# A change to a kernel

A Trainium2 kernel in raw Bass. Each change is traced through the code before it is run; then its result is given, and at the end why.

## The inputs

From the reference program:

~~~python
kernel_name = 'mk_audio_tower_d1_tok_audfeat256_r4_2c658f'
~~~

The reference program's inputs, by name, type and shape:

~~~text
x: float32 [128, 256, 64]
L0_tok_W: float32 [64, 64]
L0_attn_W_alpha: float32 [64, 64]
L0_attn_W_beta: float32 [64, 64]
L0_attn_W_unary: float32 [64, 64]
L0_attn_b_unary: float32 [64]
L0_attn_W_r: float32 [64, 64]
L0_ffn_W_gat: float32 [64, 16]
L0_ffn_att_src: float32 [4, 4]
L0_ffn_att_dst: float32 [4, 4]
L0_ffn_b_gat: float32 [16]
L0_ffn_ln_gamma: float32 [16]
L0_ffn_ln_beta: float32 [16]
L0_ffn_W1: float32 [4, 64, 128]
L0_ffn_b1: float32 [4, 128]
L0_ffn_W2: float32 [4, 128, 64]
L0_ffn_b2: float32 [4, 64]
L0_ffn_edge_index: int32 [2, 262144]
~~~

## The kernel

This version passes the check below. Parts that the changes do not touch are left out, as marked.

~~~python
import numpy as np
from contextlib import ExitStack
import concourse.bass as bass
from concourse import mybir
F32 = mybir.dt.float32
I32 = mybir.dt.int32
BF16 = mybir.dt.bfloat16
ALU = mybir.AluOpType
ACT = mybir.ActivationFunctionType
AX = mybir.AxisListType
def audio_tower(nc, x, tok_w, w_alpha, w_beta, w_unary, b_unary, w_r, w_gat, att_src, att_dst,
                b_gat, ln_gamma, ln_beta, w1, b1, w2, b2, edges, out):
    P = 128
    B, L, F = x.shape
    POOL = 4
    SEQ = L // POOL
    M = B * SEQ
    TILES = M // P
    E = edges.shape[1]
    W = E // P
    HALF = W // 2
    NE, _, HID = w1.shape
    HEADS = att_src.shape[0]
    HC = HEADS * NE
    ROW = HC + HEADS
    EXT = HC + 2 * HEADS
    EPS = 1e-5
    BIG = 1e30
    SRC_BITS = M.bit_length() - 1
    NODE = 1 << (2 * SRC_BITS + 2)
    FAR = 1 << (2 * SRC_BITS + 1)
    TILE_BIT = SRC_BITS + P.bit_length() - 1
    LOG_W, LOG_E = W.bit_length() - 1, E.bit_length() - 1
    STEP = 512
    HEADS_N = E // STEP
    C = 32
    HC2 = C // 2
    CHUNK = P * C
    MAX_CHUNKS = E // CHUNK
    PAD = 64
    OUTC = HEADS + HEADS + HC
    SUMS = HEADS + HC
    NS = TILES + 1
    RING = 4
    GA = 4
    FRAMES = 4
    GB = 4
    NB = TILES // GB
    GE = 8
    NG = TILES // GE
    sorted_rows = nc.dram_tensor("sorted_rows", (HEADS_N, STEP), F32).ap()
    sorted_padded = nc.dram_tensor("sorted_padded", (PAD + E + CHUNK,), F32).ap()
    table = nc.dram_tensor("table", (M, ROW), F32).ap()
    inject = nc.dram_tensor("inject", (E + M, HEADS), F32).ap()
    results = nc.dram_tensor("results", (E, OUTC), F32).ap()
    with ExitStack() as ctx:
        def sb(name, shape, dt=F32):
            return ctx.enter_context(nc.sbuf_tensor(name, shape, dt))
        def sem(name):
            return ctx.enter_context(nc.semaphore(name))
# ... lines 61 to 89 left out
        bg = sb("bg", [P, HC])
        gamma = sb("gamma", [P, HC])
        beta = sb("beta", [P, HC])
        sort = [sb("sort0", [P, W]), sb("sort1", [P, W])]
        h = sb("h", [P, TILES, F])
        xn = sb("xn", [P, TILES, F])
        xn2_t = sb("xn2_t", [F, M])
        arena = sb("arena", [P, TILES * NE * F])
        ext = sb("ext", [P, TILES, EXT])
        ends = sb("ends", [P, TILES, OUTC])
# ... lines 100 to 105 left out
        count = sb("count", [P, 2, TILES])
        has = sb("has", [P, 2, TILES])
        start_f = sb("start_f", [P, TILES])
        start_i = sb("start_i", [P, TILES], I32)
        end_i = sb("end_i", [P, TILES], I32)
        chunks_f = sb("chunks_f", [1, 1])
        chunks_i = sb("chunks_i", [1, 1], I32)
        def carve(base, at, *shape, partitions=P):
            size = int(np.prod(shape))
            ap = base[0:partitions, at:at + size]
            names = "abcd"[:len(shape)]
            if len(shape) > 1:
                ap = ap.rearrange(f"p ({' '.join(names)}) -> p {' '.join(names)}",
                                  **{n: s for n, s in zip(names[1:], shape[1:])})
            return ap, at + size
        def several(n, at, *shape, **kw):
            made = []
            for _ in range(n):
                a, at = carve(arena, at, *shape, **kw)
                made.append(a)
            return made, at
        x_t, after = several(3, 0, GB * P, partitions=F + 1)
# ... lines 128 to 140 left out
        experts = arena[:, :].rearrange("p (t e f) -> p t e f", e=NE, f=F)
# ... lines 142 to 174 left out
        clamped = sb("clamped", [P, ROW])
        at = 0
        mg, at = carve(sort[0], at, 3, TILES, HEADS)
        mtop, at = carve(sort[0], at, TILES, HEADS)
        cmp, at = carve(sort[0], at, TILES, NE)
        gate, at = carve(sort[0], at, TILES, NE)
        sc, at = carve(sort[0], at, TILES, NE)
        st2 = sb("st2", [P, 2, TILES])
        HPP = HEADS_N // P
# ... lines 184 to 195 left out
        pt = [ctx.enter_context(nc.psum_tensor(f"pt{i}", [P, 1024], F32)) for i in range(4)]
        names = """weights_in edges_in frames_in0 frames_in1 frames_in2 frames_in3 lane_ready ident_ready mask_ready
            node_ready zeros_ready prep_pe prep_act prep_dve v_chain sorted_ops turned up_done down_done
            hi_ready frames_free frames_t_done frames_t_ready logits_done logits_free shifted pool_exp
            pool_steps pool_max pooled p_chain inverse norm_mean norm_centred norm_squared norm_var norm_sd norm_scale norm_done x_t_done x_t_ready t_done t_ready
            score_done score_ready score_masked att_done att_ready attn_added ext_x_done
            ext_x_ready ext_done ext_ready hidden_done hidden_ready expert_done expert_ready
            b2_in b2_split srt_out heads_split heads_counted row_idx row_in0 row_in1 row_in2 row_in3 row_used bound_ready shift_in table_out zero_out scatter_ready scattered
            keys_in keys_free inj_in inj_free idx_a idx_b rows_a_in rows_b_in rows_a_free rows_b_free
            e_chain h_copied tail_ready tail_t state_ready carry_t exp_go exp_done res_ready res_out
            far_idx ends_idx ends_in clamped_in mg_go mg_exp f_chain var_go sd_ready gate_go gate_exp
            y_done out_done pad_out results_zero held_pe held_pool""".split()
        S = {n: sem(n) for n in names}
        def hold(eng, name, value):
            eng.wait_ge(S[name], value)
            eng.sem_inc(S["held_" + ("pe" if eng is nc.tensor else "pool")], 1)
        class Counted:
            def __init__(self, eng, s, first=0):
                self.eng, self.s, self.n = eng, s, 0
                self.first = first
            def mark(self, ins):
                ins.then_inc(self.s, 1)
                self.n += 1
            def link(self, ins):
                self.mark(ins)
                self.eng.wait_ge(self.s, self.first + self.n)
        block = ctx.enter_context(nc.Block())
        IN_ROW = LOG_W - 1
        IN_ROW_OPS = 4 * IN_ROW * (IN_ROW + 1) // 2
        def level_start(k):
            ops, cur = IN_ROW_OPS, (IN_ROW * (IN_ROW + 1) // 2) % 2
            for j in range(LOG_W, k):
                if j == LOG_W:
                    ops += 2 + 4 * (LOG_W - 1)
                    cur = (cur + 1 + LOG_W) % 2
                else:
                    ops += 4 * (j - LOG_W) + 2 + 12 + 28
                    cur = (cur + j - LOG_W - 1 + 4 + 7) % 2
            return ops, cur
        def level_down(k):
            ops, cur = level_start(k)
            return ops + 4 * (k - LOG_W) + 2 + 12, (cur + k - LOG_W - 1 + 4) % 2
        SORT_OPS, SORT_END = level_start(LOG_E + 1)
        def half(buf, i):
            return sort[buf][:, i * HALF:(i + 1) * HALF]
        def pairs(ap, s):
            return ap.rearrange("p (a t s) -> p a t s", t=2, s=s)
        MEAN_STAGE, VAR_STAGE = 36, 43
        TURN_SLOT = 1
        none = range(0)
        FIRST_SLOTS = range(0, 6)
        ATTENTION = {12: (range(6, 8), range(8, 11)), 13: (range(11, 13), range(13, 16)),
                     14: (range(16, NB + 3), none)}
        NORM_LEVEL = LOG_W + 3
        NODES = {15: (none, range(0, 5)), 16: (range(5, NG + 1), none)}
        EXPERT = {16: (none, range(0, 2)), 17: (range(2, 5), range(5, 7)), 18: (range(7, 10), range(10, 12))}
        LAST_SLOTS = range(12, NE * NG + 1)
        N_WEIGHTS = 19 + 3 * NE
        GATHERS = HC2 * 16
        slots = [S[f"row_in{i}"] for i in range(RING)]
        @block.sync
        def _(sp):
            words = edges.rearrange("t (p w) -> p t w", p=P)
            sp.dma_start(sort[0][:].bitcast(I32), words[:, 1, :]).then_inc(S["edges_in"], 16)
            sp.dma_start(sort[1][:].bitcast(I32), words[:, 0, :]).then_inc(S["edges_in"], 16)
# ... lines 261 to 311 left out
            sp.dma_start(sorted_padded[PAD:PAD + E].rearrange("(p c) -> p c", p=P), done[:])\
              .then_inc(S["srt_out"], 16)
            sp.wait_ge(S["ext_ready"], NG)
            sp.dma_start(table.rearrange("(t p) c -> p t c", p=P), ext[:, :, 0:ROW]).then_inc(S["table_out"], 16)
            sp.wait_ge(S["table_out"], 16)
            sp.dma_start(clamped[:], table[M - 1, :].partition_broadcast(P)).then_inc(S["clamped_in"], 16)
            def next_lane(cls):
                low, to = lower[:, cls, :], nxt[:, cls, :]
                sp.dma_start(to[0:112, :], low[1:113, 0:TILES]).then_inc(S["shift_in"], 16)
                sp.dma_start(to[112:P - 1, :], low[113:P, 0:TILES]).then_inc(S["shift_in"], 16)
                sp.dma_start(to[P - 1:P, :], low[0:1, 1:NS]).then_inc(S["shift_in"], 16)
# ... lines 323 to 326 left out
            def load_keys(k):
                first = PAD - 1 + k * CHUNK
                sp.dma_start(keys[:].bitcast(F32), bass.AP(tensor=sorted_padded.tensor, offset=first,
                                                           ap=[[C, P], [1, C + 1]]))\
                  .then_inc(S["keys_in"], 16)
# ... lines 332 to 347 left out
                sp.wait_ge(S["res_ready"], k + 1)
                sp.dma_start(res[bass.ds(k, 1), :, :].rearrange("a p c -> (a p) c"),
                             results_s[:].rearrange("p c o -> p (c o)")).then_inc(S["res_out"], 16)
            sp.wait_ge(S["bound_ready"], 2)
            next_lane(1)
            rows_out = out.rearrange("b s f -> (b s) f").rearrange("(t p) f -> p t f", p=P)
            for i in range(4):
                sp.wait_ge(S["y_done"], i + 1)
                q = TILES // 4
                sp.dma_start(rows_out[:, i * q:(i + 1) * q, :], h[:, i * q:(i + 1) * q, :])\
                  .then_inc(S["out_done"], 16)
            sp.wait_ge(S["out_done"], 64)
        @block.gpsimd
        def _(pool):
            g = nc.gpsimd
            g.memset(zeros[:], 0.0).then_inc(S["zeros_ready"], 1)
            g.memset(tok_w2[:], 0.0).then_inc(S["zeros_ready"], 1)
            g.iota(lane[:], pattern=[[0, 1]], base=0, channel_multiplier=1).then_inc(S["lane_ready"], 1)
# ... lines 366 to 377 left out
            CHAIN = ch.n + 3
# ... lines 379 to 389 left out
            A_OPS = 3
            with pool.Fori(0, TILES // GA // FRAMES) as k:
                for s in range(FRAMES):
# ... lines 393 to 399 left out
                    ch.link(g.tensor_tensor(fr, fr, lg, ALU.mult))
                    g.tensor_tensor(xn[:, mine, :], tr[:, :, 0], tr[:, :, 1], ALU.add).then_inc(S["pooled"], 1)
                    ch.link(g.tensor_tensor(lg[:, :, 0:2], fr[:, :, 0:2], fr[:, :, 2:4], ALU.add))
                    assert ch.n == A_OPS
                    g.tensor_tensor(h[:, mine, :], lg[:, :, 0], lg[:, :, 1], ALU.add).then_inc(S["pooled"], 1)
                    pool.wait_ge(S["pooled"], 2 * i + 2)
                    pool.sem_inc(S["frames_free"], 1)
            def over(ap):
                return ap.unsqueeze(2).broadcast_to([P, TILES, F])
            def centre(n):
                pool.wait_ge(S["norm_mean"], n)
                g.tensor_tensor(xn[:], h[:], over(stat[:, 0]), ALU.subtract).then_inc(S["norm_centred"], 1)
            def rescale(n):
                pool.wait_ge(S["norm_scale"], n)
                g.tensor_tensor(xn[:], xn[:], over(stat[:, 1]), ALU.mult).then_inc(S["norm_done"], 1)
            pool.wait_ge(S["inverse"], 2)
            g.tensor_tensor(xn[:], xn[:], square, ALU.mult).then_inc(S["inverse"], 1)
            centre(1)
            rescale(1)
# ... lines 419 to 435 left out
            def fetch(cls):
                for t in range(NS):
                    n = cls * NS + t
                    if n >= RING:
                        pool.wait_ge(S["row_used"], n - RING + 1)
                    g.indirect_dma_start(ring[n % RING], None, sorted_rows,
                                         bass.IndirectOffsetOnAxis(ap=row_i[:, cls, t:t + 1], axis=0))\
                     .then_inc(slots[n % RING], 16)
# ... lines 444 to 446 left out
            pool.wait_ge(S["zero_out"], 16 * 16)
            pool.wait_ge(S["ext_ready"], NG)
            pool.wait_ge(S["scatter_ready"], 1)
            for t in range(TILES):
                g.indirect_dma_start(inject, bass.IndirectOffsetOnAxis(ap=start_i[:, t:t + 1], axis=0),
                                     ext[:, t, ROW:EXT], None).then_inc(S["scattered"], 16)
            pool.wait_ge(S["table_out"], 16)
            chunks = pool.value_load(chunks_i[0:1, 0:1], min_val=1, max_val=MAX_CHUNKS)
# ... lines 455 to 461 left out
                    for c in range(HC2):
                        g.indirect_dma_start(rows[:, c, :], None, table,
                                             bass.IndirectOffsetOnAxis(ap=idx[:, c:c + 1], axis=0))\
                         .then_inc(S[landed], 16)
            fetch(1)
            hold(pool, "res_out", 16 * chunks + 16)
            for t in range(TILES):
                g.indirect_dma_start(ends[:, t, :], None, results,
                                     bass.IndirectOffsetOnAxis(ap=end_i[:, t:t + 1], axis=0))\
                 .then_inc(S["ends_in"], 16)
        @block.scalar
        def _(act):
            a = nc.scalar
            def copy(dst, src, **kw):
                return a.activation(dst, src, ACT.Copy, **kw)
            act.wait_ge(S["prep_pe"], 1)
            copy(w_score[:], pt[0][0:F, 0:F]).then_inc(S["prep_act"], 1)
            copy(wr_t[:], pt[0][0:F, 128:128 + F]).then_inc(S["prep_act"], 1)
            copy(wg_t[:], pt[0][0:HC, 256:256 + F]).then_inc(S["prep_act"], 1)
            act.wait_ge(S["prep_pe"], 2)
            copy(w_value[:], pt[1][0:F + 1, 0:F], scale=1.0 / SEQ).then_inc(S["prep_act"], 1)
            copy(w_ext[:, HC:EXT], pt[1][0:F, 128:128 + 2 * HEADS]).then_inc(S["prep_act"], 1)
            with act.Fori(0, TILES // GA // 2) as k:
                for s in range(2):
                    i = 2 * k + s
                    act.wait_ge(S["frames_t_done"], i + 1)
                    copy(frames_t[s].rearrange("p a b -> p (a b)"), pt[2 * s][:]).then_inc(S["frames_t_ready"], 1)
                    lg = logits[s].rearrange("p a b c -> p (a b c)")
                    act.wait_ge(S["shifted"], i + 1)
                    a.activation(lg, lg, ACT.Exp).then_inc(S["pool_exp"], 1)
            act.wait_ge(S["pooled"], 2 * (TILES // GA))
            a.activation(square, xn[:], ACT.Ln).then_inc(S["inverse"], 1)
            act.wait_ge(S["inverse"], 1)
            a.activation(square, square, ACT.Exp, scale=-1.0).then_inc(S["inverse"], 1)
            def squares(n):
                act.wait_ge(S["norm_centred"], n)
                a.activation(square, xn[:], ACT.Square).then_inc(S["norm_squared"], 1)
            def root(n):
                act.wait_ge(S["norm_var"], n)
                a.activation(stat[:, 1], stat[:, 1], ACT.Sqrt).then_inc(S["norm_sd"], 1)
            squares(1)
            root(1)
            def turned(k):
                ops, cur = level_start(k)
                for i in range(2):
                    act.wait_ge(S["sorted_ops"], ops - 2 * (1 - i))
                    copy(half(1 - cur, i), half(cur, i), scale=turn[:, k - LOG_W:k - LOG_W + 1])\
                        .then_inc(S["turned"], 1)
            def attention_slot(j):
                if j < NB:
                    act.wait_ge(S["x_t_done"], j + 1)
                    copy(x_t[j % 3][0:F, :], pt[2][0:F, 0:GB * P]).then_inc(S["x_t_ready"], 1)
                if 0 <= j - 1 < NB:
                    n = j - 1
                    act.wait_ge(S["t_done"], n + 1)
                    copy(t_t[n % 2], pt[2][0:F, 512:512 + GB * P]).then_inc(S["t_ready"], 1)
                    copy(value[n % 3].rearrange("p a b -> p (a b)"), pt[3][:, 512:512 + GB * F])\
                        .then_inc(S["t_ready"], 1)
# ... lines 520 to 531 left out
            def nodes_slot(j):
                if j == 0:
                    act.wait_ge(S["norm_done"], 2)
                    act.wait_ge(S["weights_in"], 16 * N_WEIGHTS)
                if j < NG:
                    act.wait_ge(S["ext_x_done"], j + 1)
                    copy(xn2_t[:, j * GE * P:(j + 1) * GE * P], pt[2][0:F, :]).then_inc(S["ext_x_ready"], 1)
                if j >= 1:
                    act.wait_ge(S["ext_done"], j)
                    copy(ext[:, (j - 1) * GE:j * GE, :],
                         pt[3][:, 512:512 + GE * EXT].rearrange("p (t c) -> p t c", c=EXT))\
                        .then_inc(S["ext_ready"], 1)
            def expert_slot(j):
                if j < NE * NG:
                    e = j % NE
                    act.wait_ge(S["hidden_done"], j + 1)
                    a.activation(hidden[j % 2], pt[2][:], ACT.Gelu, bias=b1_s[:, e:e + 1])\
                     .then_inc(S["hidden_ready"], 1)
                if j >= 1:
                    g, e = divmod(j - 1, NE)
                    act.wait_ge(S["expert_done"], j)
                    copy(experts[:, g * GE:(g + 1) * GE, e, :],
                         pt[3][:, 0:GE * F].rearrange("p (t f) -> p t f", f=F)).then_inc(S["expert_ready"], 1)
            def beside(k, part):
                for j in ATTENTION.get(k, (none, none))[part]:
                    attention_slot(j)
                for j in NODES.get(k, (none, none))[part]:
                    nodes_slot(j)
                for j in EXPERT.get(k, (none, none))[part]:
                    expert_slot(j)
# ... lines 562 to 592 left out
            with act.Fori(0, chunks) as k:
# ... lines 594 to 600 left out
                act.wait_ge(S["exp_go"], 3 * k + 1)
                a.activation(keep, keep, ACT.Exp).then_inc(S["exp_done"], 1)
                act.wait_ge(S["exp_go"], 3 * k + 2)
                a.activation(wgt[:, 0:HEADS, :], wgt[:, 0:HEADS, :], ACT.Exp).then_inc(S["exp_done"], 1)
                act.wait_ge(S["exp_go"], 3 * k + 3)
                a.activation(passing[:], passing[:], ACT.Exp).then_inc(S["exp_done"], 1)
                act.wait_ge(S["res_ready"], k + 1)
            act.wait_ge(S["mg_go"], 1)
            a.activation(mg, mg, ACT.Exp).then_inc(S["mg_exp"], 1)
            act.wait_ge(S["var_go"], 1)
            a.activation(st2[:, 1], st2[:, 1], ACT.Sqrt).then_inc(S["sd_ready"], 1)
            act.wait_ge(S["gate_go"], 1)
            a.activation(sc, sc, ACT.Exp).then_inc(S["gate_exp"], 1)
        @block.tensor
        def _(pe):
            t = nc.tensor
            pe.wait_ge(S["weights_in"], 160)
            pe.wait_ge(S["ident_ready"], 1)
            t.matmul(pt[0][0:F, 0:F], wa[:], wb[:], start=True, stop=True)
            t.transpose(pt[0][0:F, 128:128 + F], wr[:], ident[0:F, 0:F])
            t.transpose(pt[0][0:HC, 256:256 + F], w_ext[:, 0:HC], ident[0:F, 0:F]).then_inc(S["prep_pe"], 1)
            pe.wait_ge(S["prep_act"], 3)
            pe.wait_ge(S["prep_dve"], 1)
# ... lines 624 to 699 left out
            def expert_slot(j):
                if j == 0:
                    pe.wait_ge(S["ext_x_ready"], NG)
                else:
                    pe.wait_ge(S["hidden_ready"], j)
# ... lines 705 to 711 left out
                if j >= 1:
                    e = (j - 1) % NE
                    if j >= 2:
                        pe.wait_ge(S["expert_ready"], j - 1)
                    t.matmul(pt[3][:, 0:GE * F], ones_row[:], b2_rows[:, e].rearrange("p a b -> p (a b)"),
                             start=True, stop=False)
# ... lines 718 to 721 left out
            def beside(k, part):
                for j in ATTENTION.get(k, (none, none))[part]:
                    attention_slot(j)
                for j in NODES.get(k, (none, none))[part]:
                    nodes_slot(j)
                for j in EXPERT.get(k, (none, none))[part]:
                    expert_slot(j)
# ... lines 729 to 754 left out
            for j in LAST_SLOTS:
                expert_slot(j)
            pe.wait_ge(S["expert_ready"], NE * NG)
            pe.wait_ge(S["scatter_ready"], 1)
            chunks = pe.value_load(chunks_i[0:1, 0:1], min_val=1, max_val=MAX_CHUNKS)
# ... lines 760 to 768 left out
        def _(dve):
# ... lines 770 to 793 left out
            v.tensor_scalar(att_sel[:, 0], head_mask[:], att_col[:, 0:1], None, ALU.mult)
            v.tensor_scalar(att_sel[:, 1], head_mask[:], att_col[:, 1:2], None, ALU.mult).then_inc(S["prep_dve"], 1)
            dve.wait_ge(S["b2_in"], 16)
            b2_of = [b2_part[:, i].rearrange("a e f -> a (e f)") for i in range(3)]
# ... lines 798 to 806 left out
            ops = 0
            def compare(halves, lo, hi, lesser, greater):
                nonlocal ops
                v.tensor_tensor(lesser, lo, hi, ALU.min).then_inc(S["sorted_ops"], 1)
                v.tensor_tensor(greater, lo, hi, ALU.max).then_inc(S["sorted_ops"], 1)
                ops += 2
                for i in halves:
                    ended[i] = ops
            def one_half(i, src, dst, d, hi=None):
                if ended[i]:
                    dve.wait_ge(S["sorted_ops"], ended[i])
                a, b = pairs(src, d), pairs(dst, d)
                compare((i,), a[:, :, 0], a[:, :, 1] if hi is None else pairs(hi, d)[:, :, 1],
                        b[:, :, 0], b[:, :, 1])
            def both_halves(cur, d):
                for i in range(2):
                    one_half(i, half(cur, i), half(1 - cur, i), d)
                return 1 - cur
            def across_halves(cur):
                dve.wait_ge(S["sorted_ops"], max(ended))
                compare((0, 1), half(cur, 0), half(cur, 1), half(1 - cur, 0), half(1 - cur, 1))
                return 1 - cur
# ... lines 829 to 841 left out
            def means(n):
                link(v.tensor_reduce(stat[:, 0], h[:], AX.X, ALU.add))
                v.tensor_scalar(stat[:, 0], stat[:, 0], 1.0 / F, None, ALU.mult).then_inc(S["norm_mean"], 1)
            def variances(n):
                dve.wait_ge(S["norm_squared"], n)
                link(v.tensor_reduce(stat[:, 1], square, AX.X, ALU.add))
                v.tensor_scalar(stat[:, 1], stat[:, 1], 1.0 / F, EPS, ALU.mult, ALU.add).then_inc(S["norm_var"], 1)
            def factors(n):
                dve.wait_ge(S["norm_sd"], n)
                v.reciprocal(stat[:, 1], stat[:, 1]).then_inc(S["norm_scale"], 1)
            dve.sem_inc(S["frames_free"], FRAMES)
            dve.sem_inc(S["logits_free"], 2)
# ... lines 854 to 926 left out
            def words_under(cls):
                for t in range(NS):
                    n = cls * NS + t
                    dve.wait_ge(slots[n % RING], 16 * (n // RING + 1))
                    v.tensor_scalar(less[:], ring[n % RING], goal_f[:, cls, t:t + 1], 0.0, ALU.is_lt, ALU.add,
                                    accum_out=lower[:, cls, t:t + 1]).then_inc(S["row_used"], 1)
                    dve.wait_ge(S["row_used"], n + 1)
                v.scalar_tensor_tensor(lower[:, cls], row_f[:, cls], float(STEP), lower[:, cls], ALU.mult,
                                       ALU.add).then_inc(S["bound_ready"], 1)
                dve.wait_ge(S["bound_ready"], cls + 1)
            def counts(cls):
                dve.wait_ge(S["shift_in"], 48 * (cls + 1))
                link(v.tensor_tensor(count[:, cls], nxt[:, cls], lower[:, cls, 0:TILES], ALU.subtract))
                link(v.tensor_scalar(has[:, cls], count[:, cls], 0.0, None, ALU.is_gt))
# ... lines 941 to 955 left out
            def segments(ch):
                ch.link(v.tensor_scalar(segs[:], keys[:], SRC_BITS, None, ALU.logical_shift_right))
                ch.link(v.tensor_tensor(same_next[:], segs[:, 1:], segs[:, 0:C], ALU.is_equal))
            def sources(ch, idx, first, ready):
                ch.mark(v.tensor_scalar(idx[:], keys[:, 1 + first:1 + first + HC2], M - 1, None, ALU.bitwise_and))
                dve.wait_ge(ch.s, ch.first + ch.n)
                dve.sem_inc(S[ready], 1)
            segments(c1)
# ... lines 964 to 971 left out
            EDGE_OPS = 89
            with dve.Fori(0, chunks) as k:
                ch = Counted(dve, S["e_chain"], k * EDGE_OPS)
                def carried(r, n, state, op, to):
                    dve.wait_ge(S["tail_t"], 3 * k + r + 1)
                    ch.mark(v.tensor_copy(state[:, 0:1], state[:, P:P + 1]))
                    ch.link(v.tensor_copy(across[0:n], pt[3][0:n, 0:2 * P].rearrange("p (a b) -> p a b", a=2)))
                    v.tensor_tensor_scan(state[:, 1:P + 1], across[0:n, 1, :], across[0:n, 0, :], state[:, 0:1],
                                         op[0], op[1]).then_inc(S["state_ready"], 1)
                    dve.wait_ge(S["carry_t"], 3 * k + r + 1)
                    ch.link(v.tensor_copy(to, pt[3][:, 512:512 + n]))
                SUM, TOP = (ALU.mult, ALU.add), (ALU.add, ALU.max)
# ... lines 984 to 989 left out
                for i in range(HEADS):
                    ch.mark(v.tensor_tensor_scan(a_d[:, i], same[:], inj[:, :, i], 0.0, *SUM))
                dve.wait_ge(ch.s, ch.first + ch.n)
                ch.link(v.tensor_copy(tails[:, 0, 0:HEADS], a_d[:, :, C - 1]))
                v.tensor_copy(tails[:, 1, 0:HEADS], lasts[:].broadcast_to([P, HEADS])).then_inc(S["tail_ready"], 1)
                carried(0, HEADS, state_d, SUM, carry_d[:])
                for i in range(HEADS):
                    ch.mark(v.tensor_tensor_scan(a_d[:, i], same[:], inj[:, :, i], carry_d[:, i:i + 1], *SUM))
                dve.wait_ge(ch.s, ch.first + ch.n)
                dve.sem_inc(S["inj_free"], 1)
                for i, (rows, landed, free, idx, ready) in enumerate((
# ... lines 1001 to 1011 left out
                for i in range(HEADS):
                    ch.mark(v.tensor_tensor_scan(top[:, i, 1:], fence[:], logit[:, i], -BIG, *TOP))
                dve.wait_ge(ch.s, ch.first + ch.n)
                ch.mark(v.tensor_copy(tails[:, 0, 0:HEADS], top[:, :, C]))
                ch.link(v.tensor_scalar(lasts[:], lasts[:], 1.0, BIG, ALU.subtract, ALU.mult))
                v.tensor_copy(tails[:, 1, 0:HEADS], lasts[:].broadcast_to([P, HEADS])).then_inc(S["tail_ready"], 1)
                carried(1, HEADS, state_m, TOP, carry_m[:])
                ch.mark(v.tensor_copy(top[:, :, 0], carry_m[:]))
                for i in range(HEADS):
                    ch.mark(v.tensor_tensor_scan(top[:, i, 1:], fence[:], logit[:, i], carry_m[:, i:i + 1], *TOP))
                dve.wait_ge(ch.s, ch.first + ch.n)
                ch.link(v.tensor_tensor(keep, top[:, :, 0:C], top[:, :, 1:], ALU.subtract))
                v.tensor_scalar(keep, keep, 0.0, None, ALU.min).then_inc(S["exp_go"], 1)
                v.tensor_tensor(wgt[:, 0:HEADS], logit, top[:, :, 1:], ALU.subtract).then_inc(S["exp_go"], 1)
                ch.link(v.tensor_tensor(passing[:], carry_m[:], top[:, :, C], ALU.subtract))
                v.scalar_tensor_tensor(passing[:], passing[:], 0.0, lasts[:].broadcast_to([P, HEADS]), ALU.min,
# ... lines 1028 to 1032 left out
                for i in range(HEADS):
                    ch.mark(v.tensor_tensor(wgt[:, HEADS + NE * i:HEADS + NE * (i + 1)], h_s[:, NE * i:NE * (i + 1)],
                                            wgt[:, i:i + 1].broadcast_to([P, NE, C]), ALU.mult))
                dve.wait_ge(ch.s, ch.first + ch.n)
                def head(c):
                    return c if c < HEADS else (c - HEADS) // NE
                for c in range(SUMS):
                    ch.mark(v.tensor_tensor_scan(part[:, c], keep[:, head(c)], wgt[:, c], 0.0, *SUM))
                dve.wait_ge(ch.s, ch.first + ch.n)
                dve.wait_ge(S["exp_done"], 3 * k + 3)
                ch.mark(v.tensor_copy(tails[:, 0, :], part[:, :, C - 1]))
                ch.mark(v.tensor_copy(tails[:, 1, 0:HEADS], passing[:]))
                v.tensor_copy(tails[:, 1, HEADS:].rearrange("p (a b) -> p a b", b=NE),
                              passing[:].unsqueeze(2).broadcast_to([P, HEADS, NE])).then_inc(S["tail_ready"], 1)
                carried(2, SUMS, state_s, SUM, carry_s[:])
                dve.wait_ge(S["res_out"], 16 * (k + 1))
# ... lines 1049 to 1053 left out
                dve.wait_ge(S["res_ready"], k + 1)
                assert ch.n == EDGE_OPS, ch.n
            words_under(1)
            counts(1)
            cf = Counted(dve, S["f_chain"])
            link, mark = cf.link, cf.mark
            def by_head(ap):
                return ap.unsqueeze(2).broadcast_to([P, TILES, HEADS])
            def last_row(lo, hi):
                return clamped[:, lo:hi].unsqueeze(1).broadcast_to([P, TILES, hi - lo])
            a_dst = ext[:, :, ROW:EXT]
            dve.wait_ge(S["clamped_in"], 16)
            link(v.tensor_tensor(mg[:, 1], ext[:, :, HC:ROW], a_dst, ALU.add))
            link(v.tensor_tensor(mg[:, 2], a_dst, last_row(HC, ROW), ALU.add))
            link(v.scalar_tensor_tensor(mg[:, 1:3], mg[:, 1:3], 0.2, mg[:, 1:3], ALU.mult, ALU.max))
            link(v.tensor_scalar(has[:], has[:], 1.0, BIG, ALU.subtract, ALU.mult))
            link(v.tensor_tensor(mg[:, 2], mg[:, 2], by_head(has[:, 1]), ALU.add))
            dve.wait_ge(S["ends_in"], 16 * TILES)
            link(v.tensor_tensor(mg[:, 0], ends[:, :, 0:HEADS], by_head(has[:, 0]), ALU.add))
            link(v.tensor_tensor(mtop, mg[:, 0], mg[:, 1], ALU.max))
            link(v.tensor_tensor(mtop, mtop, mg[:, 2], ALU.max))
            v.tensor_tensor(mg, mg, mtop.unsqueeze(1).broadcast_to([P, 3, TILES, HEADS]),
                            ALU.subtract).then_inc(S["mg_go"], 1)
            dve.wait_ge(S["mg_exp"], 1)
            link(v.tensor_tensor(mg[:, 2], mg[:, 2], by_head(count[:, 1]), ALU.mult))
            total = mtop
            mark(v.tensor_tensor(total, ends[:, :, HEADS:2 * HEADS], mg[:, 0], ALU.mult))
            agg = ends[:, :, 2 * HEADS:]
            def heads4(ap):
                return ap.rearrange("p t (h c) -> p t h c", c=NE)
            def wide(ap):
                return ap.unsqueeze(3).broadcast_to([P, TILES, HEADS, NE])
            tmp = xn[:, :, 0:HC]
            tmp2 = xn[:, :, HC:2 * HC]
            for i in range(HEADS):
                s4 = slice(NE * i, NE * (i + 1))
                def w(j):
                    return mg[:, j, :, i:i + 1].broadcast_to([P, TILES, NE])
                mark(v.tensor_tensor(agg[:, :, s4], agg[:, :, s4], w(0), ALU.mult))
                mark(v.tensor_tensor(tmp[:, :, s4], ext[:, :, s4], w(1), ALU.mult))
                mark(v.tensor_tensor(tmp2[:, :, s4], w(2), last_row(NE * i, NE * (i + 1)), ALU.mult))
            dve.wait_ge(S["f_chain"], cf.n)
            mark(v.tensor_tensor(total, total, mg[:, 1], ALU.add))
            link(v.tensor_tensor(agg, agg, tmp, ALU.add))
            mark(v.tensor_tensor(total, total, mg[:, 2], ALU.add))
            link(v.tensor_tensor(agg, agg, tmp2, ALU.add))
            link(v.tensor_scalar(total, total, 1e-16, None, ALU.add))
            link(v.reciprocal(total, total))
            for i in range(HEADS):
                s4 = slice(NE * i, NE * (i + 1))
                mark(v.tensor_tensor(agg[:, :, s4], agg[:, :, s4], total[:, :, i:i + 1].broadcast_to([P, TILES, NE]),
                                     ALU.mult))
            dve.wait_ge(S["f_chain"], cf.n)
            def per_row(ap):
                return ap[:].unsqueeze(1).broadcast_to([P, TILES, HC])
            def per_token(ap, n=HC):
                return ap.unsqueeze(2).broadcast_to([P, TILES, n])
            dve.wait_ge(S["weights_in"], 16 * N_WEIGHTS)
            link(v.tensor_tensor(agg, agg, per_row(bg), ALU.add))
            mean, sd = st2[:, 0], st2[:, 1]
            link(v.tensor_reduce(mean, agg, AX.X, ALU.add))
            link(v.tensor_scalar(mean, mean, 1.0 / HC, None, ALU.mult))
            link(v.tensor_tensor(agg, agg, per_token(mean), ALU.subtract))
            link(v.tensor_tensor(tmp, agg, agg, ALU.mult))
            link(v.tensor_reduce(sd, tmp, AX.X, ALU.add))
            v.tensor_scalar(sd, sd, 1.0 / HC, EPS, ALU.mult, ALU.add).then_inc(S["var_go"], 1)
            dve.wait_ge(S["sd_ready"], 1)
            link(v.reciprocal(sd, sd))
            link(v.tensor_tensor(agg, agg, per_token(sd), ALU.mult))
            link(v.tensor_tensor(agg, agg, per_row(gamma), ALU.mult))
            link(v.tensor_tensor(agg, agg, per_row(beta), ALU.add))
            link(v.tensor_reduce(sc, agg.rearrange("p t (h c) -> p t c h", c=NE), AX.X, ALU.add))
            link(v.tensor_scalar(sc, sc, 1.0 / HEADS, None, ALU.mult))
            link(v.memset(cmp, 0.0))
            for i in range(NE):
                for j in range(i + 1, NE):
                    link(v.tensor_tensor(mtop[:, :, 0], sc[:, :, j], sc[:, :, i], ALU.is_gt))
                    mark(v.tensor_tensor(cmp[:, :, i], cmp[:, :, i], mtop[:, :, 0], ALU.add))
                    link(v.tensor_scalar(mtop[:, :, 1], mtop[:, :, 0], -1.0, 1.0, ALU.mult, ALU.add))
                    link(v.tensor_tensor(cmp[:, :, j], cmp[:, :, j], mtop[:, :, 1], ALU.add))
            link(v.tensor_reduce(mean, sc, AX.X, ALU.max))
            v.tensor_tensor(sc, sc, per_token(mean, NE), ALU.subtract).then_inc(S["gate_go"], 1)
            link(v.tensor_scalar(cmp, cmp, 1.5, None, ALU.is_lt))
            dve.wait_ge(S["gate_exp"], 1)
            link(v.tensor_tensor(gate, sc, cmp, ALU.mult))
            link(v.tensor_reduce(mean, gate, AX.X, ALU.add))
            link(v.reciprocal(mean, mean))
            link(v.tensor_tensor(gate, gate, per_token(mean, NE), ALU.mult))
            dve.wait_ge(S["expert_ready"], NE * NG)
            q = TILES // 4
            for i in range(4):
                s = slice(i * q, (i + 1) * q)
                for e in range(NE):
                    mark(v.tensor_tensor(experts[:, s, e], experts[:, s, e],
                                         gate[:, s, e:e + 1].broadcast_to([P, q, F]), ALU.mult))
                dve.wait_ge(S["f_chain"], cf.n)
                link(v.tensor_tensor(experts[:, s, 0:2], experts[:, s, 0:2], experts[:, s, 2:4], ALU.add))
                mark(v.tensor_tensor(h[:, s, :], h[:, s, :], experts[:, s, 0], ALU.add))
                dve.wait_ge(S["f_chain"], cf.n)
                v.tensor_tensor(h[:, s, :], h[:, s, :], experts[:, s, 1], ALU.add).then_inc(S["y_done"], 1)
_INS = ["x", "L0_tok_W", "L0_attn_W_alpha", "L0_attn_W_beta", "L0_attn_W_unary", "L0_attn_b_unary",
        "L0_attn_W_r", "L0_ffn_W_gat", "L0_ffn_att_src", "L0_ffn_att_dst", "L0_ffn_b_gat",
        "L0_ffn_ln_gamma", "L0_ffn_ln_beta", "L0_ffn_W1", "L0_ffn_b1", "L0_ffn_W2", "L0_ffn_b2",
        "L0_ffn_edge_index"]
def kernel(**inputs):
    import concourse.bacc as bacc
# ... lines 1160 to 1162 left out
    for name in _INS:
        a = np.ascontiguousarray(inputs[name])
        arrays[f"in_{name}"] = a
        args.append(nc.dram_tensor(f"in_{name}", a.shape, mybir.dt.from_np(a.dtype), kind="ExternalInput").ap())
    b, l, f = inputs["x"].shape
    args.append(nc.dram_tensor("out_0", (b, l // 4, f), F32, kind="ExternalOutput").ap())
# ... lines 1169 to 1172 left out
~~~

## The check

Each version is built for the chip and then run in the instruction-level simulator with its race detector on. The run must end, and the outputs must be finite and agree with the reference within bounds. A version can fail by a data race, a semaphore race, a deadlock, NaN or inf, wrong values, a read of memory that it has not written, or a refusal by the build. The simulator fills memory that was never written with NaN and refuses most reads of bytes that still belong to an earlier tile. The race detector takes semaphore waits and drains, with what follows from them, as order. Queue order serves between TensorE's matmuls and transposes, except in the row-tile case below; on another engine it does not order a compute instruction's write after an earlier compute instruction's read, whatever the distance. It also counts as data races, when nothing orders them, two engines on one PSUM bank and 32-partition quadrant, reads included; two matmuls from different row tiles of one tiling mode into one bank and quadrant; and two Pool instructions in which different Q7 cores both read or both write the same 16 partitions, the cores being counted from each operand's start partition. A wait on an engine's compute instruction covers its earlier compute instructions. Most reads of SBUF or PSUM bytes last written under another tensor's name are refused, padding included.

## Change 1, to the kernel above

~~~diff
--- before.py
+++ after.py
@@ -203,7 +203,7 @@
             b2_in b2_split srt_out heads_split heads_counted row_idx row_in0 row_in1 row_in2 row_in3 row_used bound_ready shift_in table_out zero_out scatter_ready scattered
             keys_in keys_free inj_in inj_free idx_a idx_b rows_a_in rows_b_in rows_a_free rows_b_free
             e_chain h_copied tail_ready tail_t state_ready carry_t exp_go exp_done res_ready res_out
-            far_idx ends_idx ends_in clamped_in mg_go mg_exp f_chain var_go sd_ready gate_go gate_exp
+            ends_in0 ends_in1 ends_in2 clamped_in mg_go mg_exp f_chain var_go sd_ready gate_go gate_exp gated last_gated
             y_done out_done pad_out results_zero held_pe held_pool""".split()
         S = {n: sem(n) for n in names}
         def hold(eng, name, value):
@@ -240,7 +240,7 @@
             return sort[buf][:, i * HALF:(i + 1) * HALF]
         def pairs(ap, s):
             return ap.rearrange("p (a t s) -> p a t s", t=2, s=s)
-        MEAN_STAGE, VAR_STAGE = 36, 43
+        MEAN_STAGE, VAR_STAGE = 37, 44
         TURN_SLOT = 1
         none = range(0)
         FIRST_SLOTS = range(0, 6)
@@ -251,6 +251,7 @@
         EXPERT = {16: (none, range(0, 2)), 17: (range(2, 5), range(5, 7)), 18: (range(7, 10), range(10, 12))}
         LAST_SLOTS = range(12, NE * NG + 1)
         N_WEIGHTS = 19 + 3 * NE
+        PARTS = ((0, 12), (12, 24), (36, 28))
         GATHERS = HC2 * 16
         slots = [S[f"row_in{i}"] for i in range(RING)]
         @block.sync
@@ -351,12 +352,10 @@
             sp.wait_ge(S["bound_ready"], 2)
             next_lane(1)
             rows_out = out.rearrange("b s f -> (b s) f").rearrange("(t p) f -> p t f", p=P)
-            for i in range(4):
+            for i, (first, n) in enumerate(PARTS):
                 sp.wait_ge(S["y_done"], i + 1)
-                q = TILES // 4
-                sp.dma_start(rows_out[:, i * q:(i + 1) * q, :], h[:, i * q:(i + 1) * q, :])\
-                  .then_inc(S["out_done"], 16)
-            sp.wait_ge(S["out_done"], 64)
+                sp.dma_start(rows_out[:, first:first + n, :], h[:, first:first + n, :]).then_inc(S["out_done"], 16)
+            sp.wait_ge(S["out_done"], 16 * len(PARTS))
         @block.gpsimd
         def _(pool):
             g = nc.gpsimd
@@ -465,10 +464,11 @@
                          .then_inc(S[landed], 16)
             fetch(1)
             hold(pool, "res_out", 16 * chunks + 16)
-            for t in range(TILES):
-                g.indirect_dma_start(ends[:, t, :], None, results,
-                                     bass.IndirectOffsetOnAxis(ap=end_i[:, t:t + 1], axis=0))\
-                 .then_inc(S["ends_in"], 16)
+            for i, (first, n) in enumerate(PARTS):
+                for t in range(first, first + n):
+                    g.indirect_dma_start(ends[:, t, :], None, results,
+                                         bass.IndirectOffsetOnAxis(ap=end_i[:, t:t + 1], axis=0))\
+                     .then_inc(S[f"ends_in{i}"], 16)
         @block.scalar
         def _(act):
             a = nc.scalar
@@ -605,12 +605,18 @@
                 act.wait_ge(S["exp_go"], 3 * k + 3)
                 a.activation(passing[:], passing[:], ACT.Exp).then_inc(S["exp_done"], 1)
                 act.wait_ge(S["res_ready"], k + 1)
-            act.wait_ge(S["mg_go"], 1)
-            a.activation(mg, mg, ACT.Exp).then_inc(S["mg_exp"], 1)
-            act.wait_ge(S["var_go"], 1)
-            a.activation(st2[:, 1], st2[:, 1], ACT.Sqrt).then_inc(S["sd_ready"], 1)
-            act.wait_ge(S["gate_go"], 1)
-            a.activation(sc, sc, ACT.Exp).then_inc(S["gate_exp"], 1)
+            for i, (first, n) in enumerate(PARTS):
+                s = slice(first, first + n)
+                act.wait_ge(S["mg_go"], i + 1)
+                a.activation(mg[:, :, s], mg[:, :, s], ACT.Exp).then_inc(S["mg_exp"], 1)
+                act.wait_ge(S["var_go"], i + 1)
+                a.activation(st2[:, 1, s], st2[:, 1, s], ACT.Sqrt).then_inc(S["sd_ready"], 1)
+                act.wait_ge(S["gate_go"], i + 1)
+                a.activation(sc[:, s], sc[:, s], ACT.Exp).then_inc(S["gate_exp"], 1)
+                act.wait_ge(S["gated"], i + 1)
+                for t in range(first, first + n):
+                    copy(experts[:, t, NE - 1], experts[:, t, NE - 1], scale=gate[:, t, NE - 1:NE])\
+                        .then_inc(S["last_gated"], 1)
         @block.tensor
         def _(pe):
             t = nc.tensor
@@ -1057,10 +1063,87 @@
             counts(1)
             cf = Counted(dve, S["f_chain"])
             link, mark = cf.link, cf.mark
-            def by_head(ap):
-                return ap.unsqueeze(2).broadcast_to([P, TILES, HEADS])
-            def last_row(lo, hi):
-                return clamped[:, lo:hi].unsqueeze(1).broadcast_to([P, TILES, hi - lo])
+            def by_head(ap, n=TILES):
+                return ap.unsqueeze(2).broadcast_to([P, n, HEADS])
+            def last_row(lo, hi, n=TILES):
+                return clamped[:, lo:hi].unsqueeze(1).broadcast_to([P, n, hi - lo])
+            def merge(i, s, n):
+                def per_row(ap):
+                    return ap[:].unsqueeze(1).broadcast_to([P, n, HC])
+                def per_token(ap, c=HC):
+                    return ap.unsqueeze(2).broadcast_to([P, n, c])
+                dve.wait_ge(S[f"ends_in{i}"], 16 * n)
+                top_s, total = mtop[:, s], mtop[:, s]
+                link(v.tensor_tensor(mg[:, 0, s], ends[:, s, 0:HEADS], by_head(has[:, 0, s], n), ALU.add))
+                link(v.tensor_tensor(top_s, mg[:, 0, s], mg[:, 1, s], ALU.max))
+                link(v.tensor_tensor(top_s, top_s, mg[:, 2, s], ALU.max))
+                v.tensor_tensor(mg[:, :, s], mg[:, :, s], top_s.unsqueeze(1).broadcast_to([P, 3, n, HEADS]),
+                                ALU.subtract).then_inc(S["mg_go"], 1)
+                dve.wait_ge(S["mg_exp"], i + 1)
+                link(v.tensor_tensor(mg[:, 2, s], mg[:, 2, s], by_head(count[:, 1, s], n), ALU.mult))
+                mark(v.tensor_tensor(total, ends[:, s, HEADS:2 * HEADS], mg[:, 0, s], ALU.mult))
+                agg = ends[:, s, 2 * HEADS:]
+                tmp, tmp2 = xn[:, s, 0:HC], xn[:, s, HC:2 * HC]
+                for j in range(HEADS):
+                    s4 = slice(NE * j, NE * (j + 1))
+                    def w(kind):
+                        return mg[:, kind, s, j:j + 1].broadcast_to([P, n, NE])
+                    mark(v.tensor_tensor(agg[:, :, s4], agg[:, :, s4], w(0), ALU.mult))
+                    mark(v.tensor_tensor(tmp[:, :, s4], ext[:, s, s4], w(1), ALU.mult))
+                    mark(v.tensor_tensor(tmp2[:, :, s4], w(2), last_row(NE * j, NE * (j + 1), n), ALU.mult))
+                dve.wait_ge(S["f_chain"], cf.n)
+                mark(v.tensor_tensor(total, total, mg[:, 1, s], ALU.add))
+                link(v.tensor_tensor(agg, agg, tmp, ALU.add))
+                mark(v.tensor_tensor(total, total, mg[:, 2, s], ALU.add))
+                link(v.tensor_tensor(agg, agg, tmp2, ALU.add))
+                link(v.tensor_scalar(total, total, 1e-16, None, ALU.add))
+                link(v.reciprocal(total, total))
+                for j in range(HEADS):
+                    s4 = slice(NE * j, NE * (j + 1))
+                    mark(v.tensor_tensor(agg[:, :, s4], agg[:, :, s4],
+                                         total[:, :, j:j + 1].broadcast_to([P, n, NE]), ALU.mult))
+                dve.wait_ge(S["f_chain"], cf.n)
+                link(v.tensor_tensor(agg, agg, per_row(bg), ALU.add))
+                mean, sd = st2[:, 0, s], st2[:, 1, s]
+                link(v.tensor_reduce(mean, agg, AX.X, ALU.add))
+                link(v.tensor_scalar(mean, mean, 1.0 / HC, None, ALU.mult))
+                link(v.tensor_tensor(agg, agg, per_token(mean), ALU.subtract))
+                link(v.tensor_tensor(tmp, agg, agg, ALU.mult))
+                link(v.tensor_reduce(sd, tmp, AX.X, ALU.add))
+                v.tensor_scalar(sd, sd, 1.0 / HC, EPS, ALU.mult, ALU.add).then_inc(S["var_go"], 1)
+                mark(v.tensor_tensor(agg, agg, per_row(gamma), ALU.mult))
+                dve.wait_ge(S["sd_ready"], i + 1)
+                link(v.reciprocal(sd, sd))
+                link(v.tensor_tensor(agg, agg, per_token(sd), ALU.mult))
+                link(v.tensor_tensor(agg, agg, per_row(beta), ALU.add))
+                sc_s, cmp_s, gate_s = sc[:, s], cmp[:, s], gate[:, s]
+                link(v.tensor_reduce(sc_s, agg.rearrange("p t (h c) -> p t c h", c=NE), AX.X, ALU.add))
+                mark(v.tensor_scalar(sc_s, sc_s, 1.0 / HEADS, None, ALU.mult))
+                link(v.memset(cmp_s, 0.0))
+                for a in range(NE):
+                    for b in range(a + 1, NE):
+                        link(v.tensor_tensor(mtop[:, s, 0], sc_s[:, :, b], sc_s[:, :, a], ALU.is_gt))
+                        mark(v.tensor_tensor(cmp_s[:, :, a], cmp_s[:, :, a], mtop[:, s, 0], ALU.add))
+                        link(v.tensor_scalar(mtop[:, s, 1], mtop[:, s, 0], -1.0, 1.0, ALU.mult, ALU.add))
+                        link(v.tensor_tensor(cmp_s[:, :, b], cmp_s[:, :, b], mtop[:, s, 1], ALU.add))
+                link(v.tensor_reduce(mean, sc_s, AX.X, ALU.max))
+                v.tensor_tensor(sc_s, sc_s, per_token(mean, NE), ALU.subtract).then_inc(S["gate_go"], 1)
+                link(v.tensor_scalar(cmp_s, cmp_s, 1.5, None, ALU.is_lt))
+                dve.wait_ge(S["gate_exp"], i + 1)
+                link(v.tensor_tensor(gate_s, sc_s, cmp_s, ALU.mult))
+                link(v.tensor_reduce(mean, gate_s, AX.X, ALU.add))
+                link(v.reciprocal(mean, mean))
+                v.tensor_tensor(gate_s, gate_s, per_token(mean, NE), ALU.mult).then_inc(S["gated"], 1)
+                dve.wait_ge(S["gated"], i + 1)
+                for e in range(NE - 1):
+                    mark(v.tensor_tensor(experts[:, s, e], experts[:, s, e],
+                                         gate_s[:, :, e:e + 1].broadcast_to([P, n, F]), ALU.mult))
+                dve.wait_ge(S["f_chain"], cf.n)
+                mark(v.tensor_tensor(experts[:, s, 0], experts[:, s, 0], experts[:, s, 1], ALU.add))
+                link(v.tensor_tensor(h[:, s, :], h[:, s, :], experts[:, s, 2], ALU.add))
+                link(v.tensor_tensor(h[:, s, :], h[:, s, :], experts[:, s, 0], ALU.add))
+                dve.wait_ge(S["last_gated"], s.start + n)
+                v.tensor_tensor(h[:, s, :], h[:, s, :], experts[:, s, NE - 1], ALU.add).then_inc(S["y_done"], 1)
             a_dst = ext[:, :, ROW:EXT]
             dve.wait_ge(S["clamped_in"], 16)
             link(v.tensor_tensor(mg[:, 1], ext[:, :, HC:ROW], a_dst, ALU.add))
@@ -1068,89 +1151,9 @@
             link(v.scalar_tensor_tensor(mg[:, 1:3], mg[:, 1:3], 0.2, mg[:, 1:3], ALU.mult, ALU.max))
             link(v.tensor_scalar(has[:], has[:], 1.0, BIG, ALU.subtract, ALU.mult))
             link(v.tensor_tensor(mg[:, 2], mg[:, 2], by_head(has[:, 1]), ALU.add))
-            dve.wait_ge(S["ends_in"], 16 * TILES)
-            link(v.tensor_tensor(mg[:, 0], ends[:, :, 0:HEADS], by_head(has[:, 0]), ALU.add))
-            link(v.tensor_tensor(mtop, mg[:, 0], mg[:, 1], ALU.max))
-            link(v.tensor_tensor(mtop, mtop, mg[:, 2], ALU.max))
-            v.tensor_tensor(mg, mg, mtop.unsqueeze(1).broadcast_to([P, 3, TILES, HEADS]),
-                            ALU.subtract).then_inc(S["mg_go"], 1)
-            dve.wait_ge(S["mg_exp"], 1)
-            link(v.tensor_tensor(mg[:, 2], mg[:, 2], by_head(count[:, 1]), ALU.mult))
-            total = mtop
-            mark(v.tensor_tensor(total, ends[:, :, HEADS:2 * HEADS], mg[:, 0], ALU.mult))
-            agg = ends[:, :, 2 * HEADS:]
-            def heads4(ap):
-                return ap.rearrange("p t (h c) -> p t h c", c=NE)
-            def wide(ap):
-                return ap.unsqueeze(3).broadcast_to([P, TILES, HEADS, NE])
-            tmp = xn[:, :, 0:HC]
-            tmp2 = xn[:, :, HC:2 * HC]
-            for i in range(HEADS):
-                s4 = slice(NE * i, NE * (i + 1))
-                def w(j):
-                    return mg[:, j, :, i:i + 1].broadcast_to([P, TILES, NE])
-                mark(v.tensor_tensor(agg[:, :, s4], agg[:, :, s4], w(0), ALU.mult))
-                mark(v.tensor_tensor(tmp[:, :, s4], ext[:, :, s4], w(1), ALU.mult))
-                mark(v.tensor_tensor(tmp2[:, :, s4], w(2), last_row(NE * i, NE * (i + 1)), ALU.mult))
-            dve.wait_ge(S["f_chain"], cf.n)
-            mark(v.tensor_tensor(total, total, mg[:, 1], ALU.add))
-            link(v.tensor_tensor(agg, agg, tmp, ALU.add))
-            mark(v.tensor_tensor(total, total, mg[:, 2], ALU.add))
-            link(v.tensor_tensor(agg, agg, tmp2, ALU.add))
-            link(v.tensor_scalar(total, total, 1e-16, None, ALU.add))
-            link(v.reciprocal(total, total))
-            for i in range(HEADS):
-                s4 = slice(NE * i, NE * (i + 1))
-                mark(v.tensor_tensor(agg[:, :, s4], agg[:, :, s4], total[:, :, i:i + 1].broadcast_to([P, TILES, NE]),
-                                     ALU.mult))
-            dve.wait_ge(S["f_chain"], cf.n)
-            def per_row(ap):
-                return ap[:].unsqueeze(1).broadcast_to([P, TILES, HC])
-            def per_token(ap, n=HC):
-                return ap.unsqueeze(2).broadcast_to([P, TILES, n])
             dve.wait_ge(S["weights_in"], 16 * N_WEIGHTS)
-            link(v.tensor_tensor(agg, agg, per_row(bg), ALU.add))
-            mean, sd = st2[:, 0], st2[:, 1]
-            link(v.tensor_reduce(mean, agg, AX.X, ALU.add))
-            link(v.tensor_scalar(mean, mean, 1.0 / HC, None, ALU.mult))
-            link(v.tensor_tensor(agg, agg, per_token(mean), ALU.subtract))
-            link(v.tensor_tensor(tmp, agg, agg, ALU.mult))
-            link(v.tensor_reduce(sd, tmp, AX.X, ALU.add))
-            v.tensor_scalar(sd, sd, 1.0 / HC, EPS, ALU.mult, ALU.add).then_inc(S["var_go"], 1)
-            dve.wait_ge(S["sd_ready"], 1)
-            link(v.reciprocal(sd, sd))
-            link(v.tensor_tensor(agg, agg, per_token(sd), ALU.mult))
-            link(v.tensor_tensor(agg, agg, per_row(gamma), ALU.mult))
-            link(v.tensor_tensor(agg, agg, per_row(beta), ALU.add))
-            link(v.tensor_reduce(sc, agg.rearrange("p t (h c) -> p t c h", c=NE), AX.X, ALU.add))
-            link(v.tensor_scalar(sc, sc, 1.0 / HEADS, None, ALU.mult))
-            link(v.memset(cmp, 0.0))
-            for i in range(NE):
-                for j in range(i + 1, NE):
-                    link(v.tensor_tensor(mtop[:, :, 0], sc[:, :, j], sc[:, :, i], ALU.is_gt))
-                    mark(v.tensor_tensor(cmp[:, :, i], cmp[:, :, i], mtop[:, :, 0], ALU.add))
-                    link(v.tensor_scalar(mtop[:, :, 1], mtop[:, :, 0], -1.0, 1.0, ALU.mult, ALU.add))
-                    link(v.tensor_tensor(cmp[:, :, j], cmp[:, :, j], mtop[:, :, 1], ALU.add))
-            link(v.tensor_reduce(mean, sc, AX.X, ALU.max))
-            v.tensor_tensor(sc, sc, per_token(mean, NE), ALU.subtract).then_inc(S["gate_go"], 1)
-            link(v.tensor_scalar(cmp, cmp, 1.5, None, ALU.is_lt))
-            dve.wait_ge(S["gate_exp"], 1)
-            link(v.tensor_tensor(gate, sc, cmp, ALU.mult))
-            link(v.tensor_reduce(mean, gate, AX.X, ALU.add))
-            link(v.reciprocal(mean, mean))
-            link(v.tensor_tensor(gate, gate, per_token(mean, NE), ALU.mult))
-            dve.wait_ge(S["expert_ready"], NE * NG)
-            q = TILES // 4
-            for i in range(4):
-                s = slice(i * q, (i + 1) * q)
-                for e in range(NE):
-                    mark(v.tensor_tensor(experts[:, s, e], experts[:, s, e],
-                                         gate[:, s, e:e + 1].broadcast_to([P, q, F]), ALU.mult))
-                dve.wait_ge(S["f_chain"], cf.n)
-                link(v.tensor_tensor(experts[:, s, 0:2], experts[:, s, 0:2], experts[:, s, 2:4], ALU.add))
-                mark(v.tensor_tensor(h[:, s, :], h[:, s, :], experts[:, s, 0], ALU.add))
-                dve.wait_ge(S["f_chain"], cf.n)
-                v.tensor_tensor(h[:, s, :], h[:, s, :], experts[:, s, 1], ALU.add).then_inc(S["y_done"], 1)
+            for i, (first, n) in enumerate(PARTS):
+                merge(i, slice(first, first + n), n)
 _INS = ["x", "L0_tok_W", "L0_attn_W_alpha", "L0_attn_W_beta", "L0_attn_W_unary", "L0_attn_b_unary",
         "L0_attn_W_r", "L0_ffn_W_gat", "L0_ffn_att_src", "L0_ffn_att_dst", "L0_ffn_b_gat",
         "L0_ffn_ln_gamma", "L0_ffn_ln_beta", "L0_ffn_W1", "L0_ffn_b1", "L0_ffn_W2", "L0_ffn_b2",
~~~

### Trace

1. Hunks in order.
- Names: `far_idx ends_idx ends_in` go; `ends_in0 ends_in1 ends_in2 gated last_gated` come, net two more semaphores.
- `MEAN_STAGE, VAR_STAGE` go from 36, 43 to 37, 44.
- `PARTS = ((0, 12), (12, 24), (36, 28))` is new.
- SP: three stores of `h` instead of four, on `y_done` and `out_done`.
- Pool: the 64 end gathers count into three semaphores.
- ACT: Exp, Sqrt, Exp per part, then one scaled copy per tile of `experts[:, t, NE - 1]`, counted by `last_gated`.
- DVE: the tail becomes `merge(i, s, n)`, over `ends`, `mg`, `mtop`, `xn`, `st2`, `sc`, `cmp`, `gate`, `experts`, `h`. The wait on `expert_ready` disappears.

2. Semaphore names. Does any line still use a removed name? The printed users of `ends_in` were the gather and one DVE wait, both replaced. No printed line uses `far_idx` or `ends_idx`; the left-out lines cannot be read for it. The list is below the 256 semaphores the Trainium skill gives a core, of which some are reserved.

3. Stage constants. Could moving the norm work by one stage cross a turn and make a cycle? The DVE loop that consumes the constants is left out, but `level_start` gives the counts. The slots point to LOG_W = 11, with turned levels 12 to 18. If stages are counted after the in-row part, level 11 has 11, level 12 has 1 + 1 + 3 + 7 = 12, and level 13 has 13. Level 14, which is `NORM_LEVEL`, then begins at index 36. By `level_down` it has 3 + 1 + 3 = 7 stages before the turn down (36 to 42), then 43 to 49. So 36 and 43 are the first stages of two runs, and 37 and 44 the second. The squares of the mean and the root of the variance stay in the same runs, and no crossing appears under that numbering. `means` chains on `link`, not on `sorted_ops`, so turn counts do not shift.

4. Parts cover. 0 + 12 = 12, 12 + 24 = 36, 36 + 28 = 64 = TILES. SP stores `first:first + n` after `y_done` 1, 2, 3; the final wait is 16 * 3 = 48, the full total of three DMAs, so no partial count can meet it.

5. Gathers. Part 0 sends 12 DMAs, 192 counts; `dve.wait_ge(S[f"ends_in{i}"], 16 * n)` asks 192, then 384, then 448. Each is the whole total of its own semaphore. The Trainium skill warns that DMAs sharing a semaphore can fill each other's count early; asking for the whole total avoids that. Writers of `ends[:, t, :]` for later parts touch other tiles than the part being merged.

6. First trip of `merge`, i = 0, s = 0:12. `mg[:, 1]` and `mg[:, 2]` were filled whole and linked beforehand. `mg[:, 0, s]` is written and linked, then `top_s` twice, each linked. The subtract increments `mg_go` to 1. ACT waits 1, exponentiates `mg[:, :, s]` and raises `mg_exp` to 1, which DVE awaits. `total` reuses `mtop[:, s]`: is its overwrite ordered after the subtract's read? The subtract's own completion feeds `mg_go`, ACT, then `mg_exp`, so the order holds.

7. Head loop. `agg`, `tmp`, `tmp2` are marked on disjoint four-column ranges. Then `dve.wait_ge(S["f_chain"], cf.n)` covers all. `total += mg1` is only marked, but the following `link` waits for both before `total += mg2`. That is again marked and covered by the next link before 1e-16 is added. The head divide is waited before `bg`.

8. The moved gamma multiply. `mark(... per_row(gamma))` runs while ACT takes the square root. It touches `agg`, whose last reader, `tmp = agg * agg`, was linked; ACT touches `st2[:, 1, s]` only. The reciprocal's link waits for a count that includes the gamma mark, so multiplying by `sd` reads finished data. Gamma then 1/sd gives the same product, and beta follows. `weights_in` was awaited before the first merge.

9. Ranking. `sc_s` scaled by a marked instruction, then `link(v.memset(cmp_s, 0.0))` waits for both. In the pair loop `mtop[:, s, 0]` is rewritten only after the links that cover its two readers. `mean` is rewritten by the gate sum after `gate_exp`, which follows the `gate_go` subtract that read it. `cmp_s` is linked before `gate_s` reads it.

10. Removed wait on `expert_ready`. Can DVE multiply `experts` before ACT's expert copies land? DVE gets there after `mg_exp` i + 1, an increment of an ACT compute instruction placed after the chunk loop; a wait on an engine's compute instruction covers its earlier compute instructions. Besides, PE runs `pe.wait_ge(S["expert_ready"], NE * NG)` before loading `chunks`, while DVE's `carried` waits for `tail_t` and `carry_t` in the chunk loop. Both paths close this.

11. ACT reads of `experts` and `gate`. Copies start at `gated` i + 1, raised by the final gate multiply. The Trainium skill does not let program order serve as data order on such engines, but `gated` depends on `gate_exp`, which already covers ACT's earlier writes. `scale=gate[:, t, NE - 1:NE]` is a [128, 1] SBUF pointer, a form the Trainium skill gives for ACTIVATE. Each copy is in place on its own tile.

12. DVE beside ACT. DVE writes experts 0, 1, 2; ACT writes expert 3 of the same tiles, disjoint bytes. After the f_chain wait, experts 0 += 1 is marked while `h` takes expert 2 and is linked, covering both. `h` then takes expert 0, linked. The `last_gated` wait asks s.start + n: 12, 36, 64, the exact cumulative numbers of copies, raised by one engine in order. Then `h` takes expert 3 and raises `y_done`. For NE = 4 all four experts are summed once.

13. Middle and last trips. For i = 1, ACT waits `mg_go` 2 only after its 12 copies; DVE raises it after finishing part 0, which needed those copies. For i = 2, waits are 3 everywhere and `last_gated` 64. No cycle. SP reading part 0 of `h` meets DVE writing tiles 12:36, disjoint.

14. Shapes and legality. `by_head(..., n)` and `last_row(..., n)` broadcast to n; `mg[:, :, s]` is [P, 3, n, HEADS], with the top broadcast over 3. `xn[:, s, HC:2 * HC]` was used at the same columns before. All new operands are SBUF starting at partition 0, and no allocation grows.

15. Weighing. No fault follows from the printed lines. The residual risk is the unseen stage hook and any unseen use of removed names. The riskiest new access is ACT's in-place gating of `experts[:, t, NE - 1]` beside DVE's final sum, closed by `dve.wait_ge(S["last_gated"], s.start + n)`. The forecast is that the version passes.

Verdict before the run: it passes the check (chance of passing: 88 in 100).

### Result

The version passed the check.

## Why change 1 passed

A near version failed with a semaphore race:

~~~text
SemaphoreRace: DVE (I-5372) waits for semaphore $196 ends_in >= 192, which can be met by Pool (I-1323) (incremented it to 16), Pool (I-1326) (incremented it to 32), Pool (I-1329) (incremented it to 48), Pool (I-1332) (incremented it to 64), Pool (I-1335) (incremented it to 80), Pool (I-1338) (incremented it to 96), Pool (I-1341) (incremented it to 112), Pool (I-1344) (incremented it to 128), Pool (I-1347) (incremented it to 144), Pool (I-1350) (incremented it to 160), Pool (I-1353) (incremented it to 176), Pool (I-1356) (incremented it to 192) and also by Pool (I-1365) (incremented it to 240), Pool (I-1368) (incremented it to 256), Pool (I-1371) (incremented it to 272), Pool (I-1374) (increm [cut]
~~~

From that version to this one:

~~~diff
--- before.py
+++ after.py
@@ -204,5 +204,5 @@
             keys_in keys_free inj_in inj_free idx_a idx_b rows_a_in rows_b_in rows_a_free rows_b_free
             e_chain h_copied tail_ready tail_t state_ready carry_t exp_go exp_done res_ready res_out
-            far_idx ends_idx ends_in clamped_in mg_go mg_exp f_chain var_go sd_ready gate_go gate_exp gated last_gated
+            ends_in0 ends_in1 ends_in2 clamped_in mg_go mg_exp f_chain var_go sd_ready gate_go gate_exp gated last_gated
             y_done out_done pad_out results_zero held_pe held_pool""".split()
         S = {n: sem(n) for n in names}
@@ -465,8 +465,9 @@
             fetch(1)
             hold(pool, "res_out", 16 * chunks + 16)
-            for t in range(TILES):
-                g.indirect_dma_start(ends[:, t, :], None, results,
-                                     bass.IndirectOffsetOnAxis(ap=end_i[:, t:t + 1], axis=0))\
-                 .then_inc(S["ends_in"], 16)
+            for i, (first, n) in enumerate(PARTS):
+                for t in range(first, first + n):
+                    g.indirect_dma_start(ends[:, t, :], None, results,
+                                         bass.IndirectOffsetOnAxis(ap=end_i[:, t:t + 1], axis=0))\
+                     .then_inc(S[f"ends_in{i}"], 16)
         @block.scalar
         def _(act):
@@ -1072,5 +1073,5 @@
                 def per_token(ap, c=HC):
                     return ap.unsqueeze(2).broadcast_to([P, n, c])
-                dve.wait_ge(S["ends_in"], 16 * (s.start + n))
+                dve.wait_ge(S[f"ends_in{i}"], 16 * n)
                 top_s, total = mtop[:, s], mtop[:, s]
                 link(v.tensor_tensor(mg[:, 0, s], ends[:, s, 0:HEADS], by_head(has[:, 0, s], n), ALU.add))
~~~

The riskiest point is merging part 0 while gathers for later tiles are still in flight. The near version counted all 64 gathers on `ends_in`, up to 1024. DVE waited for `16 * (s.start + n)`, which is 192 for part 0. The message says that this wait can be met by the twelve Pool increments up to 192 and also by later ones, such as I-1365, which takes the count to 240. So 192 does not identify the first twelve gathers.

The Trainium skill's DMA page states the same rule: the engines finish independently, so DMAs in flight on one semaphore can fill each other's count. It records stale reads from this on trn2.

This version increments `S[f"ends_in{i}"]`, and DVE waits with `dve.wait_ge(S[f"ends_in{i}"], 16 * n)`. The thresholds 192, 384 and 448 are each the whole total of 12, 24 or 28 gathers, so no other increment can meet them.

The kernel before the change kept one semaphore safely because its single wait asked for `16 * TILES`, the full total.

The other new hand-over, ACT's gating of the last expert, is closed by `dve.wait_ge(S["last_gated"], s.start + n)`: 12, 36 and 64, each incremented by ACT instructions, not DMAs.

The trace in hindsight. The forecast was right. Step 5 decided it: 192, 384 and 448 recount as the full totals of three separate semaphores, and it named the shared-count hazard that the near version's message reports. The last step ranked ACT's gating as riskiest, while the near version broke at the gathers; step 5 had already closed that place. Step 3 rested on left-out lines, since the code using `MEAN_STAGE` and `VAR_STAGE` is not printed; its stage numbering was conditional. Step 2 left unseen uses of removed names open. The result settles both doubts for the simulator run.

To carry over. When one group of DMAs in flight together is split so that a consumer starts on a first part, check that each wait asks for the whole total of a semaphore only that part increments; a prefix of a count shared with later DMAs that may be in flight does not show which DMAs landed.
